# A change to a kernel

A Trainium2 kernel in raw Bass. Each change is traced through the code before it is run; then its result is given, and at the end why.

## The kernel

This version passes the check below. Parts that the changes do not touch are left out, as marked.

~~~python
from contextlib import ExitStack
import concourse.bass as bass
from concourse import mybir
F32 = mybir.dt.float32
BF16 = mybir.dt.bfloat16
ALU = mybir.AluOpType
ACT = mybir.ActivationFunctionType
AX = mybir.AxisListType
P = 128
SEQ = 512
NT = SEQ // P
HD = 8
NH = 16
# ... lines 14 to 16 left out
SCALE = float(HD) ** -0.5
LN_EPS = 1e-5
OFF_DIAG = {0: (512, 384), 2: (896, 128), 1: (1024, 256)}
HEAD_COLS = 1280
def ds(start, size):
    return bass.ds(start, size)
def tile_of(T, b, t):
    return T[:, ds(NT * b + t, 1), :].rearrange("p a d -> p (a d)")
def attention_stage(nc, C, XT, OUT, A, gqa, NB):
    VD = 8 if gqa else 16
# ... lines 27 to 36 left out
    def head(s):
        g, c = s // 4, s % 4
        if gqa:
            return s // 2, g, 64 * (s % 2), g
        h = 2 * g + (c % 2) + 8 * (c // 2)
        return h // 2, h // 2, 64 * (h % 2), 2 * g + c % 2
    with ExitStack() as ctx:
        def sb(name, shape, dt=F32):
            return ctx.enter_context(nc.sbuf_tensor(A + name, shape, dt))
        def sem(name):
            return C["sems"].enter_context(nc.semaphore(A + name))
        wqkv = sb("wqkv", [P, QKV])
        wout = sb("wout", [P, P])
        lnw = sb("lnw", [P, 2])
        lam = sb("lam", [P, 4, 4])
        lam_s = sb("lam_s", [P, 8])
        stats = sb("stats", [P, NT, 6])
        mv = sb("mv", [P, NT, 2])
        rstd = sb("rstd", [P, 2, NT])
        xn = sb("xn", [P, NT, P])
        xnT = sb("xnT", [P, SEQ])
        qk = sb("qk", [P, NT, QK])
        sq = sb("sq", [P, QK])
        ss = sb("ss", [P, NT, 32])
        rs = sb("rs", [P, NT, 32])
        rotA = sb("rotA", [P, QK])
        rotB = sb("rotB", [P, 2, QK])
# ... lines 64 to 68 left out
        qT = sb("qT", [P, 2, 8, SEQ], BF16)
        kT = sb("kT", [P, 2, KP, SEQ], BF16)
        V = sb("V", [P, 2, NT, NV, 32])
        PT = sb("PT", [P, 8, HEAD_COLS])
        oT = sb("oT", [P, SEQ])
        rsum = sb("rsum", [P, NT, 4])
        u = sb("u", [P, NT, 4, VD])
        y = sb("y", [P, NT, P])
        yT = sb("yT", [P, SEQ])
# ... lines 78 to 83 left out
        S = ctx.enter_context(nc.psum_tensor(A + "S", [P, 2, 1536], F32))
        O = ctx.enter_context(nc.psum_tensor(A + "O", [P, 512], F32))
        M = ctx.enter_context(nc.psum_tensor(A + "M", [P, 512], F32))
        Mb = M[:, :].bitcast(BF16)
        w_loaded = sem("w_loaded")
        w_scaled = sem("w_scaled")
        stats_ready = sem("stats_ready")
        rstd_ready = sem("rstd_ready")
        xn_ready = sem("xn_ready")
        xT_filled = sem("xT_filled")
        xT_copied = sem("xT_copied")
# ... lines 95 to 103 left out
        scores_ready = sem("scores_ready")
        probs_ready = sem("probs_ready")
        av_ready = sem("av_ready")
        o_copied = sem("o_copied")
        o_turned = sem("o_turned")
        o_used = sem("o_used")
        y_ready = sem("y_ready")
        yT_filled = sem("yT_filled")
        yT_copied = sem("yT_copied")
        proj_filled = sem("proj_filled")
        out_done = sem("out_done")
        zeroed = sem("zeroed")
# ... lines 116 to 124 left out
            x_loaded = sem("x_loaded")
            lam_sums = sem("lam_sums")
            lam_exps = sem("lam_exps")
            ss_ready = sem("ss_ready")
            rs_ready = sem("rs_ready")
        def pe_program(pe):
            def turn_x(c):
                pe.wait_ge(xn_ready, c + 1)
                for t in range(NT):
                    last = pe.transpose(M[:, t * P:(t + 1) * P], xn[:, t, :], C["ident"][:, :])
                last.then_inc(xT_filled, 1)
# ... lines 136 to 183 left out
            def turn_o(b, g):
                pe.wait_ge(o_copied, 4 * b + g + 1)
                for t in range(NT):
                    last = pe.transpose(M[:, t * P:(t + 1) * P], oT[:, t * P:(t + 1) * P],
                                        C["ident"][:, :])
                last.then_inc(o_turned, 1)
# ... lines 190 to 239 left out
            def turn_y(b):
                pe.wait_ge(y_ready, b + 1)
                for t in range(NT):
                    last = pe.transpose(M[:, t * P:(t + 1) * P], y[:, t, :], C["ident"][:, :])
                last.then_inc(yT_filled, 1)
# ... lines 245 to 339 left out
            def copy_xT(c):
                act.wait_ge(xT_filled, c + 1)
                act.activation(xnT[:, :], M[:, :], ACT.Copy).then_inc(xT_copied, 1)
# ... lines 343 to 350 left out
            def rms(c):
                if gqa:
                    return
                act.wait_ge(ss_ready, c + 1)
                act.activation(rs[:, :, :], ss[:, :, :], ACT.Ln, scale=1.0 / HD,
                               bias=C["rms_eps"][:, 0:1])
                act.drain()
                act.activation(rs[:, :, :], rs[:, :, :], ACT.Exp, scale=-0.5
                               ).then_inc(rs_ready, 1)
            def copy_yT(b):
                act.wait_ge(yT_filled, b + 1)
                act.activation(yT[:, :], M[:, :], ACT.Copy).then_inc(yT_copied, 1)
# ... lines 363 to 421 left out
                pool.tensor_tensor(rstd[:, 0, :], mv[:, :, 1], C["ln_eps"][:, :], ALU.add)
                pool.drain()
                pool.tensor_tensor(rstd[:, 0, :], rstd[:, 0, :], C["half"][:, 0:NT], ALU.pow
                                   ).then_inc(rstd_ready, 1)
# ... lines 426 to 433 left out
                    pool.tensor_tensor(rstd[:, 1, :], rstd[:, 1, :], C["half"][:, 0:NT], ALU.pow
                                       ).then_inc(rstd2_ready, 1)
# ... lines 436 to 559 left out
            def copy_o(b, g):
                v.wait_ge(av_ready, 4 * b + g + 1)
                if not (isinstance(b, int) and b == 0 and g == 0):
                    v.wait_ge(o_turned, 4 * b + g)
                v.tensor_copy(oT[:, :], O[:, :]).then_inc(o_copied, 1)
# ... lines 565 to 724 left out
        with nc.Block() as block:
            @block.sync
            def _(sp):
                sp.dma_start(wqkv[:, :], C["wqkv_dram"]).then_inc(w_loaded, 16)
                sp.dma_start(wout[:, :], C["wout_dram"]).then_inc(w_loaded, 16)
                if gqa:
                    sp.dma_start(lnw[:, 0:1], C["ln1w_dram"]).then_inc(w_loaded, 16)
                else:
                    for i in range(4):
                        sp.dma_start(lam[:, i, :], C["lam_dram"][i].unsqueeze(0).to_broadcast([P, 4])
                                     ).then_inc(w_loaded, 16)
                    for b in range(NB):
                        if b:
                            sp.wait_ge(x_loaded, 16 * b)
                        sp.dma_start(XT[:, 4 * b:4 * b + 4, :], C["x_dram"][b].rearrange(
                            "(t p) d -> p t d", p=P)).then_inc(x_loaded, 16)
            @block.tensor
            def _(pe):
                run(pe, pe_program)
            @block.scalar
            def _(act):
                run(act, act_program)
            @block.gpsimd
            def _(pool):
                run(pool, pool_program)
# ... lines 750 to 755 stand in the diff
    with eng.Fori(1, NB // 2 - 1) as pair:
        for par in range(2):
            step(2 * pair + par, par, False, False)
    step(NB - 2, 0, False, False)
    step(NB - 1, 1, False, True)
def expert_stage(nc, C, XT, H, NB):
    E, F = 8, 256
    FC = F // P
    with ExitStack() as ctx:
        def sb(name, shape, dt=F32):
            return ctx.enter_context(nc.sbuf_tensor("moe_" + name, shape, dt))
        def ps(name, shape, dt=F32):
            return ctx.enter_context(nc.psum_tensor("moe_" + name, shape, dt))
        def sem(name):
            return C["sems"].enter_context(nc.semaphore("moe_" + name))
# ... lines 771 to 775 left out
        stats = sb("stats", [P, NT, 6])
        mv = sb("mv", [P, NT, 2])
        rstd = sb("rstd", [P, NT])
# ... lines 779 to 793 left out
        D = ps("D", [P, 2, 512])
        M = ps("M", [P, 512])
        w_loaded = sem("w_loaded")
        w_scaled = sem("w_scaled")
        stats_ready = sem("stats_ready")
        rstd_ready = sem("rstd_ready")
# ... lines 800 to 811 left out
        def pe_program(pe):
# ... lines 813 to 817 left out
            def route(c, par):
                pe.wait_ge(hT_copied, c + 1)
                for t in range(NT):
                    last = pe.matmul(M[:, t * E:(t + 1) * E], hT[:, par, t * P:(t + 1) * P],
                                     wr[:, :], start=(t == 0), stop=(t == NT - 1),
                                     skip_group_check=True)
                last.then_inc(route_filled, 1)
            def down(b, e, first):
# ... lines 826 to 829 left out
                for t in range(NT):
                    for f in range(FC):
                        last = pe.matmul(D[:, i, t * P:(t + 1) * P],
                                         aT[:, i, f, t * P:(t + 1) * P], wd[:, e, f, :],
                                         start=(t == 0 and f == 0), stop=(f == FC - 1),
                                         skip_group_check=True)
# ... lines 836 to 891 left out
                pool.tensor_tensor(rstd[:, :], rstd[:, :], C["half"][:, 0:NT], ALU.pow
                                   ).then_inc(rstd_ready, 1)
# ... lines 894 to 999 left out
def ternary_stage(nc, C, XT, NB):
# ... lines 1001 to 1004 left out
    with ExitStack() as ctx:
        def sb(name, shape, dt=F32):
            return ctx.enter_context(nc.sbuf_tensor("ff_" + name, shape, dt))
        def ps(name, shape, dt=F32):
            return ctx.enter_context(nc.psum_tensor("ff_" + name, shape, dt))
        def sem(name):
            return C["sems"].enter_context(nc.semaphore("ff_" + name))
# ... lines 1012 to 1023 left out
        stats = sb("stats", [P, NT, 6])
        mv = sb("mv", [P, NT, 2])
        rstd = sb("rstd", [P, NT])
        xn = sb("xn", [P, NT, P])
# ... lines 1028 to 1033 left out
        M = ps("M", [P, 512])
        w_loaded = sem("w_loaded")
# ... lines 1036 to 1043 left out
        stats_ready = sem("stats_ready")
        rstd_ready = sem("rstd_ready")
        xn_ready = sem("xn_ready")
        xT_filled = sem("xT_filled")
        xT_copied = sem("xT_copied")
        h_filled = sem("h_filled")
        relu_ready = sem("relu_ready")
        sq_ready = sem("sq_ready")
        y_filled = sem("y_filled")
        y_ready = sem("y_ready")
        stored = [sem("stored0"), sem("stored1")]
# ... lines 1055 to 1106 left out
            def copy_xT(c):
                act.wait_ge(xT_filled, c + 1)
                act.activation(xT[:, :], M[:, :], ACT.Copy).then_inc(xT_copied, 1)
# ... lines 1110 to 1119 left out
        def pool_program(pool):
            def rsqrt_stats(c):
                pool.wait_ge(stats_ready, c + 1)
                pool.tensor_tensor(rstd[:, :], mv[:, :, 1], C["ln_eps"][:, :], ALU.add)
                pool.drain()
                pool.tensor_tensor(rstd[:, :], rstd[:, :], C["half"][:, 0:NT], ALU.pow
                                   ).then_inc(rstd_ready, 1)
            def step(b, par, first, last_b):
                if not last_b:
                    rsqrt_stats(b + 1)
            rsqrt_stats(0)
            pairs_of_batches(pool, NB, step)
# ... lines 1132 to 1219 left out
def to_channels(nc, C, XT, XC, NB):
    with ExitStack() as ctx:
        def sb(name, shape, dt=F32):
            return ctx.enter_context(nc.sbuf_tensor("tc_" + name, shape, dt))
        def sem(name):
            return C["sems"].enter_context(nc.semaphore("tc_" + name))
        stats = sb("stats", [P, NT, 6])
        mv = sb("mv", [P, 2, NT, 2])
        rstd = sb("rstd", [P, 2, NT])
        xn = sb("xn", [P, 2, NT, P])
        M = ctx.enter_context(nc.psum_tensor("tc_M", [P, 2, 512], F32))
        stats_ready = sem("stats_ready")
        rstd_ready = sem("rstd_ready")
        xn_ready = sem("xn_ready")
# ... lines 1234 to 1245 left out
        def act_program(act):
            def step(b, par, first, last_b):
                act.wait_ge(x_turned, b + 1)
                act.activation(XC[:, ds(b, 1), :].rearrange("p a n -> p (a n)"), M[:, par, :],
                               ACT.Copy).then_inc(x_copied, 1)
            pairs_of_batches(act, NB, step)
        def pool_program(pool):
            def step(b, par, first, last_b):
                pool.wait_ge(stats_ready, b + 1)
                pool.tensor_tensor(rstd[:, par, :], mv[:, par, :, 1], C["ln_eps"][:, :], ALU.add)
                pool.drain()
                pool.tensor_tensor(rstd[:, par, :], rstd[:, par, :], C["half"][:, 0:NT], ALU.pow
                                   ).then_inc(rstd_ready, 1)
            pairs_of_batches(pool, NB, step)
# ... lines 1260 to 1289 left out
        M = ctx.enter_context(nc.psum_tensor("fc_M", [P, 2, 512], F32))
# ... lines 1291 to 1304 left out
        def act_program(act):
            def step(b, par, first, last_b):
                if not (isinstance(b, int) and b < 2):
                    act.wait_ge(back_turned, b - 1)
                act.activation(XS[:, par, :], XC[:, ds(b, 1), :].rearrange("p a n -> p (a n)"),
                               ACT.Copy).then_inc(staged, 1)
            pairs_of_batches(act, NB, step)
        def dve_program(v):
            def step(b, par, first, last_b):
                v.wait_ge(back_turned, b + 1)
                x = XT[:, ds(4 * b, 4), :]
                v.tensor_tensor(x, M[:, par, :].rearrange("p (t n) -> p t n", t=NT), x, ALU.add
                                ).then_inc(back_added, 1)
            pairs_of_batches(v, NB, step)
# ... lines 1319 to 1324 left out
def linear_blocks(nc, C, XC, NBLK, NB):
# ... lines 1326 to 1329 left out
    with ExitStack() as ctx:
        def sb(name, shape, dt=F32):
            return ctx.enter_context(nc.sbuf_tensor("lb_" + name, shape, dt))
        def ps(name, shape, dt=F32):
            return ctx.enter_context(nc.psum_tensor("lb_" + name, shape, dt))
        def sem(name):
            return C["sems"].enter_context(nc.semaphore("lb_" + name))
# ... lines 1337 to 1366 left out
        Q = ps("Q", [P, 512])
        K = ps("K", [P, 512])
        V = ps("V", [P, 512])
        H = ps("H", [P, 2, 512])
# ... lines 1371 to 1379 left out
        q_filled = sem("q_filled")
        k_filled = sem("k_filled")
        v_filled = sem("v_filled")
# ... lines 1383 to 1433 left out
            def project_q(g, old):
                pe.wait_ge(wqkv_loaded, 16 * block_of(g) + 16)
                if old:
                    pe.wait_ge(x_ready, g - NB + 1)
                if reused(g):
                    pe.wait_ge(fq_ready, g)
                pe.matmul(Q[:, :], wqkv[:, 0, :], state(g), start=True, stop=True
                          ).then_inc(q_filled, 1)
            def project_k(g):
                if reused(g):
                    pe.wait_ge(fk_ready, g)
                pe.matmul(K[:, :], wqkv[:, 1, :], state(g), start=True, stop=True
                          ).then_inc(k_filled, 1)
            def project_v(g):
                if reused(g):
                    pe.wait_ge(kv_ready, g)
                pe.matmul(V[:, :], wqkv[:, 2, :], state(g), start=True, stop=True
                          ).then_inc(v_filled, 1)
# ... lines 1452 to 1587 left out
            def rsqrt_stats(i, ready, mv, out, done):
                pool.wait_ge(ready, i + 1)
                pool.tensor_tensor(out[:, :], mv[:, :, 1], eps[:, 0:1].to_broadcast([P, NT]), ALU.add)
                pool.drain()
                pool.tensor_tensor(out[:, :], out[:, :], C["half"][:, 0:NT], ALU.pow
                                   ).then_inc(done, 1)
# ... lines 1594 to 1694 left out
        with nc.Block() as block:
            @block.sync
            def _(sp):
                sp.dma_start(prm[:, 0:BQ1, 0:NBLK], C["prm_dram"]).then_inc(prm_loaded, 16)
                def load(k, used):
# ... lines 1700 to 1705 left out
                    sp.dma_start(wo[:, :], C["bwo_dram"][k]).then_inc(wo_loaded, 16)
                    if used:
                        sp.wait_ge(h_filled, KC * NB * k)
                    sp.dma_start(w1[:, :, :], C["bw1_dram"][k].rearrange(
                        "p (c n) -> p c n", c=KC)).then_inc(w1_loaded, 16)
                    if used:
                        sp.wait_ge(ff_filled, KC * NB * k)
# ... lines 1713 to 1721 left out
def layer_stack_kernel(nc, C):
    NB, NBLK = C["x_dram"].shape[0], C["bqkv_dram"].shape[0]
    NTILES = NB * NT
    with ExitStack() as sems, ExitStack() as ctx:
        def sb(name, shape, dt=F32):
            return ctx.enter_context(nc.sbuf_tensor(name, shape, dt))
        C = dict(C, sems=sems)
        XT = sb("XT", [P, NTILES, P])
        ident = sb("ident", [P, P])
        identb = sb("identb", [P, P], BF16)
        half = sb("half", [P, NT])
        rms_eps = sb("rms_eps", [P, 1])
        ln_eps = sb("ln_eps", [P, NT])
        iota8 = sb("iota8", [P, 8])
        C = dict(C, ident=ident, identb=identb, half=half, ln_eps=ln_eps, rms_eps=rms_eps, iota8=iota8)
        const_loaded = ctx.enter_context(nc.semaphore("const_loaded"))
        masks_loaded = ctx.enter_context(nc.semaphore("masks_loaded"))
        with nc.sbuf_tensor("H", [P, NTILES, P], F32) as H:
            with ExitStack() as actx:
                cos = actx.enter_context(nc.sbuf_tensor("cos", [P, NT, HD], F32))
                masks = actx.enter_context(nc.sbuf_tensor("masks", [P, 2, P], F32))
                maskT = actx.enter_context(nc.sbuf_tensor("maskT", [P, 512], BF16))
                maskQ = actx.enter_context(nc.sbuf_tensor("maskQ", [P, 512], BF16))
                sins = actx.enter_context(nc.sbuf_tensor("sins", [P, 2, NT, HD], F32))
                with nc.Block() as block:
                    @block.sync
                    def _(sp):
                        sp.dma_start(ident[:, :], C["ident_dram"]).then_inc(const_loaded, 16)
                        sp.dma_start(iota8[:, :], C["iota8_dram"]).then_inc(const_loaded, 16)
                        sp.dma_start(cos[:, :, :], C["cos_dram"]).then_inc(const_loaded, 16)
                        sp.dma_start(sins[:, :, :, :], C["sin_dram"]).then_inc(const_loaded, 16)
                        sp.dma_start(masks[:, :, :], C["masks_dram"]).then_inc(const_loaded, 16)
                        sp.wait_ge(const_loaded, 80)
                    @block.vector
                    def _(v):
                        v.memset(half[:, :], -0.5)
                        v.memset(ln_eps[:, :], LN_EPS)
                        v.memset(rms_eps[:, :], 2.0 ** -23)
                        v.wait_ge(const_loaded, 80)
                        v.tensor_copy(identb[:, :], ident[:, :])
                        for i, m in enumerate((maskT, maskQ)):
# ... lines 1763 to 1771 stand in the diff
            expert_stage(nc, C, XT, H, NB)
        with nc.sbuf_tensor("XC", [P, NB, SEQ], F32) as XC:
            to_channels(nc, C, XT, XC, NB)
            linear_blocks(nc, C, XC, NBLK, NB)
            from_channels(nc, C, XT, XC, NB)
        ternary_stage(nc, C, XT, NB)
def kernel(**inputs):
    import numpy as np
    import concourse.bacc as bacc
    from concourse.bass_utils import run_bass_kernel_spmd
    i = {k: np.ascontiguousarray(v) for k, v in inputs.items()}
    B, T, D = i["L0_attn_x"].shape
    f = np.float32
    inv = (1.0 / f(10000.0) ** (np.arange(0, HD, 2, dtype=f) / f(HD))).astype(f)
    ang = np.outer(np.arange(T, dtype=f), inv).astype(f)
    c, s = np.cos(ang).astype(f), np.sin(ang).astype(f)
# ... lines 1788 to 1793 stand in the diff
        a = i["L1_attn_" + name]
        return a.reshape(a.shape[0], n, P).transpose(2, 1, 0)
    prm = np.concatenate([columns(n, 1) for n in
                          ("bq", "bk", "bv", "bo", "ln1_s", "ln1_b", "b2", "ln2_s", "ln2_b")]
                         + [columns("b1", 4)], 1)
    arrays = {
        "x": i["L0_attn_x"],
        "ident": np.eye(P, dtype=f),
# ... lines 1802 to 1808 stand in the diff
        "ln1w": i["L0_ffn_ln1_w"].reshape(P, 1),
        "ln2w": i["L0_ffn_ln2_w"].reshape(P, 1),
        "wg": i["L0_ffn_Wg"].transpose(1, 0, 2),
        "wu": i["L0_ffn_Wu"].transpose(1, 0, 2),
        "wd": i["L0_ffn_Wd"].reshape(8, 2, P, P).transpose(2, 0, 1, 3),
        "wr": i["L0_ffn_Wr"],
        "prm": prm,
        "bqkv": np.concatenate([i["L1_attn_" + n] for n in ("Wq", "Wk", "Wv")], 2),
        "bwo": i["L1_attn_Wo"],
# ... lines 1818 to 1827 left out
    C, feed = {"lambda_init": 0.8 - 0.6 * float(np.exp(-0.3))}, {}
    for name, a in arrays.items():
        a = np.ascontiguousarray(a)
        feed[name + "_dram"] = a
        C[name + "_dram"] = nc.dram_tensor(name + "_dram", a.shape, F32,
                                           kind="ExternalInput").ap()
# ... lines 1834 to 1837 left out
~~~

## The check

Each version is built for the chip and then run in the instruction-level simulator with its race detector on. The run must end, and the outputs must be finite and agree with the reference within bounds. A version can fail by a data race, a semaphore race, a deadlock, NaN or inf, wrong values, a read of memory that it has not written, or a refusal by the build. The simulator fills memory that was never written with NaN and refuses most reads of bytes that still belong to an earlier tile.

## Change 1, to the kernel above

~~~diff
--- before.py
+++ after.py
@@ -750,6 +750,576 @@
             @block.vector
             def _(v):
                 run(v, dve_program)
+def diff_attention(nc, C, XT, NB):
+    VD = 16
+    KR = 6 * HD
+    LATER = {0: (512, 384), 2: (896, 128), 1: (1024, 256)}
+    ROUNDS = ((0, 1), (2, 3), (4, 5, 6))
+    def head(s):
+        g, c = s // 4, s % 4
+        h = 2 * g + (c % 2) + 8 * (c // 2)
+        return h // 2, 64 * (h % 2), 2 * g + c % 2
+    own = []
+    with ExitStack() as ctx:
+        def sb(name, shape, dt=F32):
+            return ctx.enter_context(nc.sbuf_tensor("da_" + name, shape, dt))
+        def sem(name):
+            own.append(nc.alloc_semaphore(name="da_" + name))
+            return own[-1]
+        w = sb("w", [P, 5, P])
+        wout = sb("wout", [P, P])
+        rope = sb("rope", [P, 2, SEQ])
+        heads = sb("heads", [P, P])
+        lam = sb("lam", [P, 4, 4])
+        lam_s = sb("lam_s", [P, 8])
+        stats = sb("stats", [P, NT, 6])
+        mv = sb("mv", [P, NT, 2])
+        rstd = sb("rstd", [P, NT])
+        xn = sb("xn", [P, NT, P])
+        xnT = sb("xnT", [P, SEQ])
+        sq = sb("sq", [P, 2, SEQ])
+        rs = sb("rs", [P, 2, SEQ])
+        rotA = sb("rotA", [P, 2, SEQ])
+        rotB = sb("rotB", [P, 2, SEQ])
+        parts = sb("parts", [P, 2, 3, SEQ], BF16)
+        qT = sb("qT", [P, 2, 8, SEQ], BF16)
+        kT = sb("kT", [P, 2, 8, SEQ], BF16)
+        V = sb("V", [P, 2, NT, 8, 32])
+        PT = sb("PT", [P, 8, HEAD_COLS])
+        oT = sb("oT", [P, SEQ])
+        rsum = sb("rsum", [P, NT, 4])
+        u = sb("u", [P, NT, 4, VD])
+        y = sb("y", [P, NT, P])
+        yT = sb("yT", [P, SEQ])
+        stq = nc.dram_tensor("da_stq", (2, P, 6, SEQ), BF16, kind="Internal").ap()
+        stk = nc.dram_tensor("da_stk", (2, P, 6, SEQ), BF16, kind="Internal").ap()
+        S = ctx.enter_context(nc.psum_tensor("da_S", [P, 5, 512], F32))
+        O = ctx.enter_context(nc.psum_tensor("da_O", [P, 512], F32))
+        M = ctx.enter_context(nc.psum_tensor("da_M", [P, 2, 512], F32))
+        w_loaded = sem("w_loaded")
+        x_loaded = [sem("x_loaded0"), sem("x_loaded1")]
+        lam_sums = sem("lam_sums")
+        lam_exps = sem("lam_exps")
+        lam_ready = sem("lam_ready")
+        zeroed = sem("zeroed")
+        stats_ready = sem("stats_ready")
+        rstd_ready = sem("rstd_ready")
+        xn_ready = sem("xn_ready")
+        xT_filled = sem("xT_filled")
+        xT_copied = sem("xT_copied")
+        filled = [sem("q_filled"), sem("k_filled")]
+        turned_filled = [sem("qs_filled"), sem("ks_filled")]
+        sq_ready = [sem("q_sq_ready"), sem("k_sq_ready")]
+        cos_done = [sem("q_cos_done"), sem("k_cos_done")]
+        sin_done = [sem("q_sin_done"), sem("k_sin_done")]
+        rotated = [sem("q_rotated"), sem("k_rotated")]
+        ss_filled = [sem("q_ss_filled"), sem("k_ss_filled")]
+        ss_taken = [sem("q_ss_taken"), sem("k_ss_taken")]
+        rs_ready = [sem("q_rs_ready"), sem("k_rs_ready")]
+        normed = [sem("q_normed"), sem("k_normed")]
+        two_ready = [sem("q_two_ready"), sem("k_two_ready")]
+        split = [sem("q_split"), sem("k_split")]
+        stored = [sem("q_stored"), sem("k_stored")]
+        loaded = [sem("q_loaded"), sem("k_loaded")]
+        v_filled = sem("v_filled")
+        v_taken = sem("v_taken")
+        scores_ready = sem("scores_ready")
+        probs_ready = sem("probs_ready")
+        av_ready = sem("av_ready")
+        o_copied = sem("o_copied")
+        o_turned = sem("o_turned")
+        o_used = sem("o_used")
+        y_ready = sem("y_ready")
+        yT_filled = sem("yT_filled")
+        yT_copied = sem("yT_copied")
+        proj_filled = sem("proj_filled")
+        out_done = sem("out_done")
+        Q, K = 0, 1
+        def pe_program(pe):
+            def turn_x(c):
+                pe.wait_ge(xn_ready, c + 1)
+                if c >= 3:
+                    pe.wait_ge(out_done, c - 2)
+                elif c == 2:
+                    pe.wait_ge(o_used, 1)
+                elif c == 1:
+                    pe.wait_ge(ss_taken[K], 1)
+                for t in range(NT):
+                    last = pe.transpose(M[:, 0, t * P:(t + 1) * P], xn[:, t, :], C["ident"][:, :])
+                last.then_inc(xT_filled, 1)
+            def project_q(c):
+                pe.wait_ge(xT_copied, c + 1)
+                pe.matmul(M[:, 0, :], w[:, 0, :], xnT[:, :], start=True, stop=True
+                          ).then_inc(filled[Q], 1)
+            def project_k(c):
+                if c >= 2:
+                    pe.wait_ge(o_used, 4 * (c - 2) + 3)
+                elif c == 1:
+                    pe.wait_ge(v_taken, 1)
+                pe.matmul(M[:, 1, :], w[:, 2, :], xnT[:, :], start=True, stop=True
+                          ).then_inc(filled[K], 1)
+            def project_qs(c):
+                pe.wait_ge(cos_done[Q], c + 1)
+                pe.matmul(M[:, 0, :], w[:, 1, :], xnT[:, :], start=True, stop=True
+                          ).then_inc(turned_filled[Q], 1)
+            def project_ks(c):
+                pe.wait_ge(sin_done[Q], c + 1)
+                pe.matmul(M[:, 0, :], w[:, 3, :], xnT[:, :], start=True, stop=True
+                          ).then_inc(turned_filled[K], 1)
+            def sum_q(c):
+                pe.wait_ge(sq_ready[Q], c + 1)
+                if c >= 2:
+                    pe.wait_ge(o_used, 4 * (c - 2) + 4)
+                else:
+                    pe.wait_ge(cos_done[K], c + 1)
+                pe.matmul(M[:, 1, :], heads[:, :], sq[:, Q, :], start=True, stop=True
+                          ).then_inc(ss_filled[Q], 1)
+            def sum_k(c):
+                pe.wait_ge(sq_ready[K], c + 1)
+                pe.wait_ge(sin_done[K], c + 1)
+                pe.matmul(M[:, 0, :], heads[:, :], sq[:, K, :], start=True, stop=True
+                          ).then_inc(ss_filled[K], 1)
+            def project_v(c):
+                pe.wait_ge(ss_taken[Q], c + 1)
+                if c >= 2:
+                    pe.wait_ge(yT_copied, c - 1)
+                for t in range(NT):
+                    last = pe.matmul(M[:, 1, t * P:(t + 1) * P], xnT[:, t * P:(t + 1) * P], w[:, 4, :],
+                                     start=(t == 0), stop=(t == NT - 1), skip_group_check=True)
+                last.then_inc(v_filled, 1)
+            def turn_o(b, g):
+                pe.wait_ge(o_copied, 4 * b + g + 1)
+                for t in range(NT):
+                    last = pe.transpose(M[:, 0 if g == 0 else 1, t * P:(t + 1) * P],
+                                        oT[:, t * P:(t + 1) * P], C["ident"][:, :])
+                last.then_inc(o_turned, 1)
+            def turn_y(p):
+                pe.wait_ge(y_ready, p + 1)
+                for t in range(NT):
+                    last = pe.transpose(M[:, 1, t * P:(t + 1) * P], y[:, t, :], C["ident"][:, :])
+                last.then_inc(yT_filled, 1)
+            def project_out(p):
+                pe.wait_ge(yT_copied, p + 1)
+                for t in range(NT):
+                    last = pe.matmul(M[:, 0, t * P:(t + 1) * P], yT[:, t * P:(t + 1) * P], wout[:, :],
+                                     start=(t == 0), stop=(t == NT - 1), skip_group_check=True)
+                last.then_inc(proj_filled, 1)
+            def operands(m, i):
+                pair, r, _ = head(2 * (m % 8) + i)
+                par = (m // 8) % 2
+                return qT[r:r + KR, par, pair, :], kT[r:r + KR, par, pair, :]
+            def score_two_banks(m, i):
+                if m % 8 == 0 and i == 0:
+                    pe.wait_ge(loaded[Q], 4 * m + 32)
+                    pe.wait_ge(loaded[K], 4 * m + 32)
+                if m:
+                    pe.wait_ge(probs_ready, 3 * m - 2 if i == 0 else 3 * m)
+                q, k = operands(m, i)
+                pe.matmul(S[:, 3 * i, :], C["identb"][:, :], C["maskT"][:, :], start=True, stop=False,
+                          skip_group_check=True)
+                for j in range(NT):
+                    pe.matmul(S[:, 3 * i, j * P:(j + 1) * P], k[:, j * P:(j + 1) * P],
+                              q[:, j * P:(j + 1) * P], start=False, stop=(j == NT - 1),
+                              skip_group_check=True)
+                pe.matmul(S[:, 3 * i + 1, 0:384], k[:, 0:P], q[:, P:SEQ], start=True, stop=True,
+                          skip_group_check=True)
+                pe.matmul(S[:, 3 * i + 1, 384:512], k[:, 2 * P:3 * P], q[:, 3 * P:SEQ], start=True,
+                          stop=True, skip_group_check=True).then_inc(scores_ready, 1)
+            def score_shared_bank(m):
+                if m:
+                    pe.wait_ge(probs_ready, 3 * m - 1)
+                for i in range(2):
+                    q, k = operands(m, i)
+                    last = pe.matmul(S[:, 2, 256 * i:256 * i + 256], k[:, P:2 * P], q[:, 2 * P:SEQ],
+                                     start=True, stop=True, skip_group_check=True)
+                last.then_inc(scores_ready, 1)
+            def weigh(n, part):
+                if part == 0:
+                    pe.wait_ge(probs_ready, 6 * n + 6)
+                    if n:
+                        pe.wait_ge(o_copied, n)
+                for r in ROUNDS[part]:
+                    j, off = r // 2, r % 2
+                    for c in range(4):
+                        s = 4 * n + c
+                        if off:
+                            o, cols = LATER[j]
+                        else:
+                            o, cols = j * P, P
+                        q0 = SEQ - cols if off else j * P
+                        last = pe.matmul(O[32 * c:32 * c + 32, q0:q0 + cols],
+                                         V[:, (n // 4) % 2, j, head(s % NH)[2], :],
+                                         PT[:, s % 8, o:o + cols], start=(r == 0), stop=(r == 6),
+                                         skip_group_check=True)
+                if part == 2:
+                    last.then_inc(av_ready, 1)
+            pe.wait_ge(w_loaded, 16 * 8)
+            turn_x(0)
+            project_q(0)
+            project_k(0)
+            project_qs(0)
+            project_ks(0)
+            sum_q(0)
+            sum_k(0)
+            project_v(0)
+            pe.wait_ge(zeroed, 1)
+            score_two_banks(0, 0)
+            score_shared_bank(0)
+            score_two_banks(0, 1)
+            for b in range(NB + 1):
+                p, c = b - 1, b + 1
+                tail, now, then = b >= 1, b < NB, b + 1 < NB
+                for s in range(NH):
+                    m = 8 * b + s // 2 + 1
+                    if m < 8 * NB:
+                        if s % 2 == 0:
+                            score_two_banks(m, 0)
+                        else:
+                            score_shared_bank(m)
+                            score_two_banks(m, 1)
+                    if s == 0 and then:
+                        if b == 0:
+                            turn_x(c)
+                        project_q(c)
+                    if s == 1 and then:
+                        project_k(c)
+                    if s == 2 and then:
+                        project_qs(c)
+                    if s == 3 and tail:
+                        if then:
+                            pe.wait_ge(cos_done[K], c + 1)
+                        else:
+                            pe.wait_ge(o_used, 4 * p + 3)
+                        turn_o(p, 3)
+                    if s == 4 and then:
+                        project_ks(c)
+                    if s == 5 and then:
+                        sum_q(c)
+                    if s == 6 and then:
+                        sum_k(c)
+                    if s == 6 and tail:
+                        if then:
+                            pe.wait_ge(ss_taken[Q], c + 1)
+                        turn_y(p)
+                    if s == 7 and now:
+                        if then:
+                            pe.wait_ge(ss_taken[K], c + 1)
+                        else:
+                            pe.wait_ge(out_done, p)
+                        turn_o(b, 0)
+                    if s == 8 and then:
+                        project_v(c)
+                    if s == 9 and tail:
+                        if now:
+                            pe.wait_ge(o_used, 4 * b + 1)
+                        else:
+                            pe.wait_ge(out_done, p)
+                        project_out(p)
+                    if s == 11 and now:
+                        if then:
+                            pe.wait_ge(v_taken, c + 1)
+                        else:
+                            pe.wait_ge(yT_copied, p + 1)
+                        turn_o(b, 1)
+                    if s == 12 and c + 1 < NB:
+                        turn_x(c + 1)
+                    if s == 15 and now:
+                        pe.wait_ge(o_used, 4 * b + 2)
+                        turn_o(b, 2)
+                    n = 4 * b + s // 4
+                    if s % 4 == 3 and now:
+                        weigh(n, 0)
+                    elif s % 4 < 2 and 1 <= n <= 4 * NB:
+                        weigh(n - 1, s % 4 + 1)
+        def act_program(act):
+            def copy_xT(c):
+                act.wait_ge(xT_filled, c + 1)
+                if c:
+                    act.wait_ge(v_filled, c)
+                act.activation(xnT[:, :], M[:, 0, :], ACT.Copy).then_inc(xT_copied, 1)
+            def square(c, x):
+                act.wait_ge(filled[x], c + 1)
+                if c:
+                    act.wait_ge(ss_filled[x], c)
+                act.activation(sq[:, x, :], M[:, x, :], ACT.Square).then_inc(sq_ready[x], 1)
+            def rms(c, x):
+                act.wait_ge(ss_filled[x], c + 1)
+                if c:
+                    act.wait_ge(normed[x], c)
+                act.activation(rs[:, x, :], M[:, 1 - x, :], ACT.Ln, scale=1.0 / HD,
+                               bias=C["rms_eps"][:, 0:1]).then_inc(ss_taken[x], 1)
+                act.drain()
+                act.activation(rs[:, x, :], rs[:, x, :], ACT.Exp, scale=-0.5).then_inc(rs_ready[x], 1)
+            def copy_v(c):
+                act.wait_ge(v_filled, c + 1)
+                act.wait_ge(zeroed, 1)
+                if c >= 2:
+                    act.wait_ge(av_ready, 4 * (c - 1))
+                act.activation(V[:, c % 2, :, :, 0:VD].rearrange("p t h d -> p (t h) d"),
+                               M[:, 1, :].rearrange("p (a d) -> p a d", d=VD), ACT.Copy
+                               ).then_inc(v_taken, 1)
+            def copy_yT(p):
+                act.wait_ge(yT_filled, p + 1)
+                act.activation(yT[:, :], M[:, 1, :], ACT.Copy).then_inc(yT_copied, 1)
+            def exp_two_banks(m, i):
+                act.wait_ge(scores_ready, 3 * m + 2 * i + 1)
+                if i == 0 and m % 2 == 0 and m >= 4:
+                    act.wait_ge(av_ready, m // 2 - 1)
+                act.activation(PT[:, (2 * m + i) % 8, 0:1024].rearrange("p (a n) -> p a n", a=2),
+                               S[:, 3 * i:3 * i + 2, :], ACT.Exp, scale=SCALE).then_inc(probs_ready, 1)
+            def exp_shared_bank(m):
+                act.wait_ge(scores_ready, 3 * m + 2)
+                s = 2 * m % 8
+                act.activation(PT[:, s:s + 2, 1024:1280], S[:, 2, :].rearrange("p (a n) -> p a n", a=2),
+                               ACT.Exp, scale=SCALE).then_inc(probs_ready, 1)
+            act.preload_act_table_set("natural_log_exp_and_others")
+            act.wait_ge(lam_sums, 1)
+            act.activation(lam_s[:, 2:4], lam_s[:, 0:2], ACT.Exp).then_inc(lam_exps, 1)
+            copy_xT(0)
+            square(0, Q)
+            square(0, K)
+            rms(0, Q)
+            rms(0, K)
+            copy_v(0)
+            exp_two_banks(0, 0)
+            exp_shared_bank(0)
+            exp_two_banks(0, 1)
+            for b in range(NB + 1):
+                p, c = b - 1, b + 1
+                tail, then = b >= 1, b + 1 < NB
+                for s in range(NH):
+                    if then and s == 0 and b == 0:
+                        copy_xT(c)
+                    m = 8 * b + s // 2 + 1
+                    if m < 8 * NB:
+                        if s % 2 == 0:
+                            exp_two_banks(m, 0)
+                        else:
+                            exp_shared_bank(m)
+                            exp_two_banks(m, 1)
+                    if then:
+                        if s == 1:
+                            square(c, Q)
+                        if s == 2:
+                            square(c, K)
+                        if s == 6:
+                            rms(c, Q)
+                        if s == 7:
+                            rms(c, K)
+                        if s == 9:
+                            copy_v(c)
+                    if s == 7 and tail:
+                        copy_yT(p)
+                    if s == 13 and c + 1 < NB:
+                        copy_xT(c + 1)
+        def pool_program(pool):
+            def rsqrt_stats(c):
+                pool.wait_ge(stats_ready, c + 1)
+                pool.tensor_tensor(rstd[:, :], mv[:, :, 1], C["ln_eps"][:, :], ALU.add)
+                pool.drain()
+                pool.tensor_tensor(rstd[:, :], rstd[:, :], C["half"][:, 0:NT], ALU.pow
+                                   ).then_inc(rstd_ready, 1)
+            def rotate(c, x):
+                pool.wait_ge(sin_done[x], c + 1)
+                pool.tensor_tensor(rotA[:, x, :], rotA[:, x, :], rotB[:, x, :], ALU.add
+                                   ).then_inc(rotated[x], 1)
+            def third(c, x):
+                pool.wait_ge(two_ready[x], c + 1)
+                pool.tensor_tensor(parts[:, x, 2, :], rotB[:, x, :], parts[:, x, 1, :], ALU.subtract
+                                   ).then_inc(split[x], 1)
+            rsqrt_stats(0)
+            rotate(0, Q)
+            rotate(0, K)
+            third(0, Q)
+            third(0, K)
+            rsqrt_stats(1)
+            for b in range(NB - 1):
+                c = b + 1
+                rotate(c, Q)
+                rotate(c, K)
+                third(c, Q)
+                third(c, K)
+                if c + 1 < NB:
+                    rsqrt_stats(c + 1)
+        def dve_program(v):
+            def normalise(c):
+                v.wait_ge(x_loaded[c % 2], 16 * (c // 2 + 1))
+                if c:
+                    v.wait_ge(xT_filled, c)
+                for t in range(NT):
+                    v.bn_stats(stats[:, t, :], tile_of(XT, c, t))
+                v.drain()
+                for t in range(NT):
+                    last = v.bn_aggr(mv[:, t, :], stats[:, t, :])
+                last.then_inc(stats_ready, 1)
+                v.wait_ge(rstd_ready, c + 1)
+                for t in range(NT):
+                    last = v.tensor_scalar(xn[:, t, :], tile_of(XT, c, t), mv[:, t, 0:1],
+                                           rstd[:, t:t + 1], ALU.subtract, ALU.mult)
+                last.then_inc(xn_ready, 1)
+            def cosines(c, x):
+                v.wait_ge(sq_ready[x], c + 1)
+                v.tensor_tensor(rotA[:, x, :], M[:, x, :], rope[:, 0, :], ALU.mult
+                                ).then_inc(cos_done[x], 1)
+            def sines(c, x):
+                v.wait_ge(turned_filled[x], c + 1)
+                if c:
+                    v.wait_ge(split[x], c)
+                v.tensor_tensor(rotB[:, x, :], M[:, 0, :], rope[:, 1, :], ALU.mult
+                                ).then_inc(sin_done[x], 1)
+            def split_two(c, x):
+                v.wait_ge(rotated[x], c + 1)
+                v.wait_ge(rs_ready[x], c + 1)
+                v.tensor_tensor(rotA[:, x, :], rotA[:, x, :], rs[:, x, :], ALU.mult
+                                ).then_inc(normed[x], 1)
+                v.drain()
+                if c:
+                    v.wait_ge(stored[x], 48 * c)
+                v.tensor_copy(parts[:, x, 0, :], rotA[:, x, :])
+                v.drain()
+                v.tensor_tensor(rotB[:, x, :], rotA[:, x, :], parts[:, x, 0, :], ALU.subtract)
+                v.drain()
+                v.tensor_copy(parts[:, x, 1, :], rotB[:, x, :]).then_inc(two_ready[x], 1)
+            def copy_o(b, g):
+                n = 4 * b + g
+                v.wait_ge(av_ready, n + 1)
+                if n:
+                    v.wait_ge(o_turned, n)
+                v.tensor_copy(oT[:, :], O[:, :]).then_inc(o_copied, 1)
+            def combine(b, g):
+                v.wait_ge(o_turned, 4 * b + g + 1)
+                o = M[:, 0 if g == 0 else 1, :]
+                v.reciprocal(rsum[:, :, :], o.rearrange("p (t c d) -> p t c d", t=NT, c=4)[:, :, :, VD])
+                v.drain()
+                v.tensor_scalar(rsum[:, :, 2:4], rsum[:, :, 2:4], lam_s[:, 6:7], None, ALU.mult)
+                v.drain()
+                v.tensor_tensor(u[:, :, :, :].rearrange("p t c d -> p (t c) d"),
+                                o.rearrange("p (a d) -> p a d", d=32)[:, :, 0:VD],
+                                rsum[:, :, :].rearrange("p t c -> p (t c)").unsqueeze(2).to_broadcast(
+                                    [P, 4 * NT, VD]), ALU.mult).then_inc(o_used, 1)
+                v.drain()
+                if g == 0 and b:
+                    v.wait_ge(yT_filled, b)
+                last = v.tensor_tensor(
+                    y[:, :, 32 * g:32 * g + 32].rearrange("p t (c d) -> p t c d", c=2),
+                    u[:, :, 0:2, :], u[:, :, 2:4, :], ALU.add)
+                if g == 3:
+                    last.then_inc(y_ready, 1)
+                else:
+                    v.drain()
+            def add_out(p):
+                v.wait_ge(proj_filled, p + 1)
+                x = XT[:, 4 * p:4 * p + 4, :]
+                v.tensor_tensor(x, M[:, 0, :].rearrange("p (t d) -> p t d", t=NT), x, ALU.add
+                                ).then_inc(out_done, 1)
+            v.memset(V[:, :, :, :, :], 0.0)
+            v.drain()
+            v.memset(V[:, :, :, :, VD:VD + 1], 1.0).then_inc(zeroed, 1)
+            normalise(0)
+            v.wait_ge(w_loaded, 16 * 8)
+            v.tensor_tensor(lam[:, 0, :], lam[:, 0, :], lam[:, 1, :], ALU.mult)
+            v.tensor_tensor(lam[:, 2, :], lam[:, 2, :], lam[:, 3, :], ALU.mult)
+            v.drain()
+            v.tensor_reduce(lam_s[:, 0:2], lam[:, 0:4:2, :], AX.X, ALU.add).then_inc(lam_sums, 1)
+            v.wait_ge(lam_exps, 1)
+            v.tensor_scalar(lam_s[:, 4:5], lam_s[:, 2:3], -1.0, None, ALU.mult)
+            v.drain()
+            v.tensor_tensor(lam_s[:, 5:6], lam_s[:, 3:4], lam_s[:, 4:5], ALU.add)
+            v.drain()
+            v.tensor_scalar(lam_s[:, 6:7], lam_s[:, 5:6], -C["lambda_init"], None, ALU.add)
+            cosines(0, Q)
+            cosines(0, K)
+            sines(0, Q)
+            sines(0, K)
+            split_two(0, Q)
+            split_two(0, K)
+            normalise(1)
+            for b in range(NB + 1):
+                p, c = b - 1, b + 1
+                tail, now, then = b >= 1, b < NB, b + 1 < NB
+                if tail:
+                    combine(p, 2)
+                if then:
+                    cosines(c, Q)
+                if tail:
+                    copy_o(p, 3)
+                if then:
+                    cosines(c, K)
+                    sines(c, Q)
+                if tail:
+                    combine(p, 3)
+                if then:
+                    sines(c, K)
+                if now:
+                    copy_o(b, 0)
+                if then:
+                    split_two(c, Q)
+                if now:
+                    combine(b, 0)
+                if then:
+                    split_two(c, K)
+                if c + 1 < NB:
+                    normalise(c + 1)
+                if now:
+                    copy_o(b, 1)
+                if tail:
+                    add_out(p)
+                if now:
+                    combine(b, 1)
+                    copy_o(b, 2)
+        def sp_program(sp):
+            def load_x(b):
+                sp.dma_start(XT[:, 4 * b:4 * b + 4, :], C["x_dram"][b].rearrange("(t p) d -> p t d", p=P)
+                             ).then_inc(x_loaded[b % 2], 16)
+            def store_q(c):
+                sp.wait_ge(split[Q], c + 1)
+                if c >= 2:
+                    sp.wait_ge(loaded[Q], 32 * (c - 1))
+                sp.dma_start(stq[c % 2, :, 0:3, :], parts[:, Q, 0:1, :].to_broadcast([P, 3, SEQ])
+                             ).then_inc(stored[Q], 16)
+                sp.dma_start(stq[c % 2, :, 3:5, :], parts[:, Q, 1:2, :].to_broadcast([P, 2, SEQ])
+                             ).then_inc(stored[Q], 16)
+                sp.dma_start(stq[c % 2, :, 5:6, :], parts[:, Q, 2:3, :]).then_inc(stored[Q], 16)
+            def store_k(c):
+                sp.wait_ge(split[K], c + 1)
+                if c >= 2:
+                    sp.wait_ge(loaded[K], 32 * (c - 1))
+                sp.dma_start(stk[c % 2, :, 0:3, :], parts[:, K, 0:3, :]).then_inc(stored[K], 16)
+                sp.dma_start(stk[c % 2, :, 3:5, :], parts[:, K, 0:2, :]).then_inc(stored[K], 16)
+                sp.dma_start(stk[c % 2, :, 5:6, :], parts[:, K, 0:1, :]).then_inc(stored[K], 16)
+            def load(c, x, dram, T):
+                sp.wait_ge(stored[x], 48 * (c + 1))
+                if c >= 2:
+                    sp.wait_ge(scores_ready, 24 * (c - 1))
+                for e in range(2):
+                    sp.dma_start(
+                        T[64 * e:64 * e + KR, c % 2, :, :],
+                        dram[c % 2].rearrange("(p e d) s n -> e (d s) p n", e=2, d=HD)[e]
+                    ).then_inc(loaded[x], 16)
+            load_x(0)
+            sp.dma_start(w[:, :, :], C["a_w_dram"]).then_inc(w_loaded, 16)
+            sp.dma_start(heads[:, :], C["heads_dram"]).then_inc(w_loaded, 16)
+            sp.dma_start(rope[:, :, :], C["a_rope_dram"]).then_inc(w_loaded, 16)
+            sp.dma_start(wout[:, :], C["a_wout_dram"]).then_inc(w_loaded, 16)
+            for i in range(4):
+                sp.dma_start(lam[:, i, :], C["lam_dram"][i].unsqueeze(0).to_broadcast([P, 4])
+                             ).then_inc(w_loaded, 16)
+            load_x(1)
+            for c in range(NB):
+                store_q(c)
+                store_k(c)
+                load(c, Q, stq, qT)
+                load(c, K, stk, kT)
+                if c + 2 < NB:
+                    load_x(c + 2)
+        with nc.Block() as block:
+            block.sync(sp_program)
+            block.tensor(pe_program)
+            block.scalar(act_program)
+            block.gpsimd(pool_program)
+            block.vector(dve_program)
+    nc.clear_and_free_semaphores(own)
+    nc.all_engine_barrier()
 def pairs_of_batches(eng, NB, step):
     step(0, 0, True, False)
     step(1, 1, False, False)
@@ -1763,9 +2333,7 @@
                             v.tensor_copy(m[:, :].rearrange("p (a n) -> p a n", a=NT),
                                           masks[:, i:i + 1, :].to_broadcast([P, NT, P]))
                 A = dict(C, cos=cos, maskT=maskT, maskQ=maskQ)
-                attention_stage(nc, dict(A, sin=sins[:, 0, :, :], wqkv_dram=C["a_wqkv_dram"],
-                                         wout_dram=C["a_wout_dram"], stage_loads=96),
-                                XT, XT, "da_", False, NB)
+                diff_attention(nc, A, XT, NB)
                 attention_stage(nc, dict(A, sin=sins[:, 1, :, :], wqkv_dram=C["g_wqkv_dram"],
                                          wout_dram=C["g_wout_dram"], stage_loads=48),
                                 XT, H, "ga_", True, NB)
@@ -1788,6 +2356,10 @@
     cos = np.concatenate([c, c], 1).reshape(NT, P, HD).transpose(1, 0, 2)
     sins = np.stack([np.concatenate([s, -s], 1), np.concatenate([-s, s], 1)])
     sins = sins.reshape(2, NT, P, HD).transpose(2, 0, 1, 3)
+    other_half = np.arange(P) ^ 4
+    wq, wk = i["L0_attn_Wq"].T, i["L0_attn_Wk"].T
+    def by_head(a):
+        return np.tile(a.T, (P // HD, 1))
     later = np.where(np.arange(P)[:, None] > np.arange(P)[None, :], f(BIG), f(0))
     masks = np.stack([later, later.T], 1)
     def columns(name, n):
@@ -1802,7 +2374,9 @@
         "iota8": np.tile(np.arange(8, dtype=f), (P, 1)),
         "cos": cos, "sin": sins, "masks": masks,
         "lam": np.stack([i["L0_attn_lambda_" + n] for n in ("q1", "k1", "q2", "k2")]),
-        "a_wqkv": np.concatenate([i["L0_attn_" + n].T for n in ("Wq", "Wk", "Wv")], 1),
+        "a_w": np.stack([wq, wq[:, other_half], wk, wk[:, other_half], i["L0_attn_Wv"].T], 1),
+        "a_rope": np.stack([by_head(np.concatenate([c, c], 1)), by_head(np.concatenate([s, -s], 1))], 1),
+        "heads": np.kron(np.eye(P // HD, dtype=f), np.ones((HD, HD), f)),
         "a_wout": i["L0_attn_Wproj"].T,
         "g_wqkv": np.concatenate([i["L0_ffn_" + n] for n in ("Wq", "Wk", "Wv")], 1),
         "g_wout": i["L0_ffn_Wo"],
~~~

### Trace

1. Hunks in order.
 - New `diff_attention`: its own SBUF set. PSUM is `S` [P,5,512], `O`, `M` [P,2,512]. DRAM scratch is `stq`, `stk`. It allocates 53 semaphores and has five engine programs, then a clear and a barrier.
 - Call site: the `da_` `attention_stage` is replaced by `diff_attention(nc, A, XT, NB)`.
 - Host: `other_half`, `wq`, `wk`, `by_head`.
 - Arrays: `a_wqkv` becomes `a_w` [128,5,128], `a_rope` [128,2,512], `heads` [128,128].

2. Space. `S` 5 + `O` 1 + `M` 2 = 8 banks, which is exactly the PSUM. SBUF per partition: PT 40960, qT+kT 32768, V 8192, parts 6144, sq/rs/rotA/rotB 16384, the rest about 19250, so about 123.7 kB. The old stage held similar PT, qT, kT and V. NB is not printed, so no total is formed. The `da_` names do not clash, since the old `da_` call is gone.

3. Loads on `w_loaded`: w, heads, rope, wout and four lam make 8, and both waiters use `16 * 8`. `x_loaded` is split by parity. `load_x(2)` follows `store_q(0)`, hence `normalise(0)`, so the 16 seen there has one source.

4. Can `loaded[Q]` be met by mixed increments? Score m=8b waits 32b+32. Load b+1 needs split b+2, which comes from `project_q(b+1)`, issued in iteration b. PE passed the wait for m=8b at s=14 of iteration b-1 (m = 8(b-1)+8), or before the loop for b=0. So load b had landed before load b+1 could be issued. `stored` is waited at 48(c+1) by SP before the next store. Both hold.

5. DRAM and qT reuse. `store_q(2)` waits `loaded` 32, so load 0 has finished reading half 0. `load(2)` waits `scores_ready` 24, which is all of batch 0 (3*8). `parts` 0 and 1 are rewritten after `stored` 48c. Part 2 is rewritten by Pool after `two_ready`, which follows that wait.

6. Layout. `"(p e d) s n -> e (d s) p n"` has d stride 3072 = 6*512, so (d s) merges. Index e gives [48,8,512], matching `T[64*e:64*e+48, c%2, :, :]`. Head h lands at pair h//2, row 64*(h%2), as `head` says. q slots 0,0,0,1,1,2 against k slots 0,1,2,0,1,0 give the six leading products. Rows 48 to 63 are never read.

7. Rotation: `arange ^ 4` swaps halves of each 8. `[s,-s]` matches `sins[0]`. `heads` sums eight squares, and rotation keeps them. The Ln and Exp with a drain give the inverse root. The old stage's use of a sine after or before its swap, and any scaling of `wout`, are in omitted lines.

8. `M` bank 0, start: turn_x(0), copy_xT, q, square then cosines (`sq_ready`), qs after `cos_done[Q]`, ks after `sin_done[Q]`, sum_k after `sin_done[K]`. turn_x(1) follows `ss_taken[K]` 1. Bank 1: k, square and cosines, sum_q after `cos_done[K]` 1, v after `ss_taken[Q]` 1, k(1) after `v_taken` 1. Each writer follows its last reader.

9. Middle trip b=1 (c=2, p=0). Bank 0: turn_x(2) waited `o_used` 1; then q, qs, ks, sum_k; turn_o(1,0) after `ss_taken[K]` 3; project_out(0) after `o_used` 5; turn_x(3) after `out_done` 1. Bank 1: k after `o_used` 3; turn_o(0,3) after `cos_done[K]` 3; sum_q after `o_used` 4; turn_y after `ss_taken[Q]` 3; v after `yT_copied` 1; turn_o(1,1) after `v_taken` 3; turn_o(1,2) after `o_used` 6. No reader is overrun.

10. Does that trip deadlock? DVE runs combine(0,2), cosQ, copy_o(0,3), cosK, sinQ, combine(0,3), sinK, copy_o(1,0), splitQ, combine(1,0), splitK, normalise(3), copy_o(1,1), add_out(0), combine(1,1), copy_o(1,2). PE s=9 needs combine(1,0). SplitQ before it needs rms Q at ACT s=6, which is reached. copy_o(1,1) needs `av_ready` 6 from PE s=9 after project_out, whose wait is already satisfied. turn_x(3) at s=12 needs xn from normalise(3) and add_out(0), both reachable. ACT s=13 then copies.

11. Last trips. b=NB-1: turn_o(p,3) waits `o_used` 4p+3, turn_o(b,0) waits `out_done` p (add_out(p-1), last bank 0 user), and turn_o(b,1) waits `yT_copied` p+1. b=NB: weigh(4NB-1) parts 1 and 2 at s=0 and 1, and `n <= 4*NB` stops later ones. turn_o, turn_y and project_out find their DVE and ACT partners.

12. Scores: `scores_ready` is 3m+1, 3m+2, 3m+3, and `exp` waits the same values. PE reuses at 3m-2, 3m-1, 3m, one per bank group. PT: m=4 reuses m=0's slots after `av_ready` 1, which PE gives at s=5, before score m=4 at s=6. weigh(0) waits 6. PT columns 0:512, 512:896, 896:1024, 1024:1280 agree with `LATER`. All 512 columns of `S[:, 2]` are written before the shared exp.

13. `score_shared_bank`: i=0 is an even s, so r=0; i=1 is an odd s, so r=64. Two K=48 matmuls from different row tiles write `S[:, 2, 0:256]` and `S[:, 2, 256:512]` with no wait between. The PSUM page of the Trainium skill says two TensorE writes from different row tiles into one bank and quadrant collide on the chip. Does the check meet it? The same skill's tensor page says matmuls start and end in program order, and the bytes are disjoint. Both use `start=True` with no later accumulation, so cleared bits do no harm to values. Whether the race detector models row-tile collision is not shown. This stays open as the chief risk.

14. `O`: r=0 with start clears the bits of the quadrant. r=1 on columns 128:512 then overwrites, and r=2 to 6 accumulate there. The four heads use four quadrants. weigh(n) waits `o_copied` n. V parity is rewritten after `av_ready` 4(c-1), all of batch c-2. PE sees `v_taken` before batch c is weighed (project_k(1), turn_o(b,1)). Column 16 is one and 17 to 31 zero, ordered by `zeroed`.

15. Same-engine reads. In split_two each dependent op has a drain. combine drains between reciprocal, scale, multiply and add, and each op has only one PSUM input. `lam_s[6]` equals -e1+e2-init, and is used many drains later. `rotB` waits `split`, `rs` waits `normed`, `sq` waits `ss_filled`, `xnT` waits `v_filled`, and y waits `yT_filled`. yT is safe because `yT_filled` p+1 is posted by PE after project_out(p-1).

16. Teardown: every DMA semaphore's last value is waited inside the block, by SP (`stored`), PE (`loaded`, `w_loaded`) or DVE (`x_loaded`). The clear comes after the block, then `all_engine_barrier`. The block exit's ordering is not printed, but later stages already reuse SBUF across blocks.

17. Weighing. Counts, layouts and bank hand-overs close. The riskiest new access is the pair of row tiles in `S[:, 2]`, a hazard on silicon. Within the bank its columns are disjoint, PE completes in order, and ACT waits on the second matmul's `scores_ready`. The forecast is a pass, with a bank conflict report as the main alternative.

Verdict before the run: it passes the check (chance of passing: 75 in 100).

### Result

The version failed with a data race.

~~~text
PsumBankConflict: PSUM bank conflict (core 0): PE WRITE(da_S) and the earlier PE WRITE(da_S) both use PSUM bank 2, partitions 0-31, and nothing orders them: the earlier instruction is PE instruction #22 and engine PE is only synchronized with PE instructions through #10. PSUM collision: two Tensor Engine matmuls from different row tiles (stationary operands at SBUF partitions 0 and 64, tiling mode 64x128) write the same PSUM bank quadrant (partitions 0-127 and 0-127) without ordering. The PE array runs different row tiles of one tiling mode concurrently; on trn2 this is NRT error 1004 (PSUM_COLLISION) at 4 or more fp32 columns per matmul and silently wrong sums at 1-2 columns.
Prior Instruction I-423 :  PE Matmult out=[dt.float32@da_S_set+1024:[[2560, 128], [1, 256]]] in=[dt.bfloat16@da_qT_set+256:[[8192, 48], [1, 256]], dt.bfloat16@da_kT_set+128:[[8192, 48], [1, 128]]] start_tensor_calc=True stop_tensor_calc=True tile_size=(64, 128) tile_position=(0, 0) 
Current Instruction I-424 :  PE Matmult out=[dt.float32@da_S_set+1280:[[2560, 128], [1, 256]]] in=[dt.bfloat16@da_qT_set+524544:[[8192, 48], [1, 256]], dt.bfloat16@da_kT_set+524416:[[8192, 48], [1, 128]]] start_tensor_calc=True stop_tensor_calc=True tile_size=(64, 128) tile_position=(64, 0)  update:S[da_scores_ready]++1
~~~

## Trying a fix

Step 13 found this: I-423 at tile_position (0, 0) and I-424 at (64, 0) are the two matmuls of `score_shared_bank`, both in bank 2 of `da_S`. A repair must make PE wait for I-423's completion; other score banks each keep one row tile between `probs_ready` waits.

~~~diff
--- before.py
+++ after.py
@@ -825,4 +825,5 @@
         v_taken = sem("v_taken")
         scores_ready = sem("scores_ready")
+        half_scored = sem("half_scored")
         probs_ready = sem("probs_ready")
         av_ready = sem("av_ready")
@@ -933,4 +934,7 @@
                     last = pe.matmul(S[:, 2, 256 * i:256 * i + 256], k[:, P:2 * P], q[:, 2 * P:SEQ],
                                      start=True, stop=True, skip_group_check=True)
+                    if i == 0:
+                        last.then_inc(half_scored, 1)
+                        pe.wait_ge(half_scored, m + 1)
                 last.then_inc(scores_ready, 1)
             def weigh(n, part):
~~~

The first matmul of pair m raises `half_scored` to m + 1 on completion, and PE waits for that before the second row tile writes bank 2. The next increment follows this wait in PE order, so its count is exact and no deadlock arises. `scores_ready` keeps its counts. One more semaphore joins `own` and is cleared there. The main risk is a later fault, in values or hand-overs, that this early stop hid. Chance of passing: 83 in 100.

The patched version passed the check.

The pass confirms that one PE wait between the two row tiles closes the reported conflict; the patched version was not run on a chip. The patch cures the fault: `half_scored` makes the first matmul complete before the second is issued, and gives up the overlap of that pair. "one row tile" fits the K=48 matmuls; banks 0 and 3 also take the full-height mask matmul. A wait is not the only repair, although the try says that one "must" be made: `head` could order the slots so that both of a pair share a row tile, if `combine` is changed to match the new slot order.

## Why change 1 failed

The PSUM page of the Trainium skill gives the rule: different row tiles may not write one bank at the same time, and software has to order them. Disjoint columns are no excuse. Before the change, `S` was [P, 2, 1536], three banks for each of two indices, so two heads scored together likely had separate banks; the score lines are left out. The new five-bank `S` makes them share one.

A chip would be harmed (not run there): the PSUM page measured error 1004 at 4 or more fp32 columns.

The trace in hindsight. Step 13 found the exact place and the deciding rule, then let it go. It set "matmuls start and end in program order" and disjoint bytes against the collision rule. Program order does not stop overlap: the tensor page shows matmuls of different row groups starting about 4 ns apart, and its packing recipe sends each row of tiles to its own PSUM bank. Step 13 left open whether the detector models this, although the check counts a race as failure and the page gives the chip's error.

Step 17 then turned an open hazard into a pass. `64 * (h % 2)` with `for i in range(2)`, and no wait inside that loop, settled it before the run.

Step 12's score and exp counts hold on recount. The patched version adds one wait and passes, so this check found no second fault behind the first.

To carry over. When a change packs matmuls with K of 64 or less into one PSUM bank, work out each operand's start partition. Matmuls from two different row tiles of one tiling mode that write the same bank and quadrant need a wait or an explicit drain between them, or a bank each, however disjoint their columns are.
